# A change to a kernel

A Trainium2 kernel in raw Bass. Each change is traced through the code before it is run; then its result is given, and at the end why.

## The inputs

From the reference program:

~~~python
kernel_name = 'mk_lm_tower_d2_tok_ids256_r4_c89d5e'
~~~

The reference program's inputs, by name, type and shape:

~~~text
x: int32 [128, 128]
L0_tok_embed_table: float32 [25000, 150]
L0_tok_W1: float32 [75, 64]
L0_tok_b1: float32 [64]
L0_tok_W2: float32 [75, 64]
L0_tok_b2: float32 [64]
L0_tok_Wa: float32 [64, 1]
L0_tok_ba: float32 [1]
L0_attn_Wq: float32 [64, 64]
L0_attn_bq: float32 [64]
L0_attn_Wk: float32 [64, 64]
L0_attn_bk: float32 [64]
L0_attn_Wv: float32 [64, 64]
L0_attn_bv: float32 [64]
L0_attn_Wo: float32 [64, 64]
L0_attn_bo: float32 [64]
L0_ffn_ln1_w: float32 [64]
L0_ffn_ln2_w: float32 [64]
L0_ffn_wq: float32 [64, 64]
L0_ffn_wk: float32 [32, 64]
L0_ffn_wv: float32 [32, 64]
L0_ffn_wo: float32 [64, 64]
L0_ffn_router_w: float32 [8, 64]
L0_ffn_w1: float32 [8, 170, 64]
L0_ffn_w2: float32 [8, 64, 170]
L0_ffn_w3: float32 [8, 170, 64]
L1_attn_conv_w: float32 [64, 64, 5]
L1_attn_conv_b: float32 [64]
L1_attn_sqrt_beta: float32 [1, 1, 64]
L1_attn_ln_w: float32 [64]
L1_attn_ln_b: float32 [64]
L1_attn_q_w: float32 [64, 64]
L1_attn_q_b: float32 [64]
L1_attn_k_w: float32 [64, 64]
L1_attn_k_b: float32 [64]
L1_attn_v_w: float32 [64, 64]
L1_attn_v_b: float32 [64]
L1_attn_out_w: float32 [64, 64]
L1_attn_out_b: float32 [64]
L1_attn_gammas: float32 [8, 1, 1]
L1_ffn_attention_mask: float32 [8, 1, 1, 1024]
L1_ffn_wr: float32 [64, 1]
L1_ffn_br: float32 [1]
L1_ffn_w1: float32 [64, 256]
L1_ffn_b1: float32 [256]
L1_ffn_w2: float32 [256, 64]
L1_ffn_b2: float32 [64]
~~~

## The kernel

This version passes the check below. Parts that the changes do not touch are left out, as marked.

~~~python
from contextlib import ExitStack
import concourse.bass as bass
import numpy as np
from concourse import mybir
ALU = mybir.AluOpType
ACT = mybir.ActivationFunctionType
AX = mybir.AxisListType.X
F32 = mybir.dt.float32
BF16 = mybir.dt.bfloat16
I32 = mybir.dt.int32
P = 128
D = 64
GB = 4
W = GB * P
# ... lines 15 to 41 left out
def grouped(ap, width):
    return ap.rearrange("p (g w) -> p g w", w=width)
def over(ap, width):
    return ap[:, :, None].to_broadcast([ap.shape[0], ap.shape[1], width])
class Mem:
    def __init__(self, nc, ctx):
        self.nc, self.ctx, self.sems = nc, ctx, []
    def sb(self, name, shape, dt=F32):
        return self.ctx.enter_context(self.nc.sbuf_tensor(name, shape, dt))
    def ps(self, name, shape, dt=F32):
        return self.ctx.enter_context(self.nc.psum_tensor(name, shape, dt))
# ... lines 53 to 66 left out
def phase_embed_attend(nc, dram, H, ident, gathered, NB):
# ... lines 68 to 70 left out
    NG = NB // GB
# ... lines 72 to 76 left out
    with ExitStack() as ctx:
# ... lines 78 to 80 left out
        nothing = m.sb("nothing", [P, 2], I32)
# ... lines 82 to 119 left out
        S = Signals(m, "a", SLOTS,
                    gpsimd="idx_staged settled bias_added",
                    tensor="rows0_turned rows1_turned projected x_turned y_made v_made scored p_turned attended",
                    scalar="rows0_kept gate_exp0 gate_exp log_var rstd_made xT_kept v_kept p_exp pT_kept",
                    vector="rows1_kept gate_plus gated part0 part1 h0_made stats moments centred yT_kept "
                           "max_made shifted live_made live_row inv_sum inv_live att_made h_made")
# ... lines 126 to 140 left out
        with nc.Block() as block:
# ... lines 142 to 180 left out
            def _(pe):
# ... lines 182 to 194 left out
                def body(unit):
# ... lines 196 to 232 left out
                    if on:
# ... lines 234 to 241 left out
                        done.then_inc(S["v_made"], 1)
                    on, n, u = unit(SCORE)
                    if on:
                        pe.wait_ge(S["yT_kept"], S.now(n))
                        pe.wait_ge(S["shifted"], S.before(n))
# ... lines 247 to 249 left out
                        done.then_inc(S["scored"], 1)
# ... lines 251 to 260 left out
            def _(act):
# ... lines 262 to 265 left out
                nc.scalar.activation(tokw[:, :, D], b_rows[0:KE, 0:2], ACT.Copy).then_inc(folded_sb, 1)
                nc.scalar.activation(qk[:], b_x[0:KX, 0:KX], ACT.Copy, scale=D ** -0.5)\
                    .then_inc(folded_sb, 1)
                nc.scalar.activation(vo[:, 0:D], b_y[0:KX, 0:D], ACT.Copy).then_inc(folded_sb, 1)
                nc.scalar.activation(nba[:], nba[:], ACT.Copy, scale=-1.0).then_inc(folded_sb, 1)
                act.wait_ge(folded_sb, 4)
                act.wait_ge(preset, 2 * SLOTS + 3)
                def body(unit):
                    on, n, u = unit(EXP)
                    if on:
                        act.wait_ge(S["shifted"], S.now(n))
                        nc.scalar.activation(pr[u][:], pr[u][:], ACT.Exp).then_inc(S["p_exp"], 1)
                    on, n, u = unit(CENTRE)
                    if on:
# ... lines 280 to 283 left out
                        nc.scalar.activation(rstd[u][:], rstd[u][:], ACT.Exp, scale=-0.5).then_inc(S["rstd_made"], 1)
                    on, n, u = unit(SCORE)
                    if on:
                        act.wait_ge(S["v_made"], S.now(n))
# ... lines 288 to 306 left out
                    if on:
                        act.wait_ge(S["p_turned"], S.now(n))
                        act.wait_ge(S["attended"], S.past(n))
                        nc.scalar.activation(pT[u][:], b_out[:], ACT.Copy).then_inc(S["pT_kept"], 1)
                    on, n, u = unit(TURN_X)
                    if on:
                        act.wait_ge(S["x_turned"], S.now(n))
                        act.wait_ge(S["scored"], S.past(n))
                        nc.scalar.activation(xT[u][0:D, :], b_x[0:D, :], ACT.Copy).then_inc(S["xT_kept"], 1)
                pipeline(act, body)
            @block.vector
            def _(dve):
# ... lines 319 to 326 left out
                def body(unit):
# ... lines 328 to 337 left out
                    if on:
                        dve.wait_ge(S["y_made"], S.now(n))
                        dve.wait_ge(S["scored"], S.past(n))
# ... lines 341 to 346 left out
                    if on7:
                        dve.wait_ge(S["scored"], S.now(n7))
                        nc.vector.tensor_reduce(mx[u7][:], grouped(b_s[:], P), AX, ALU.max).then_inc(S["max_made"], 1)
# ... lines 350 to 356 left out
                    if on7:
                        dve.wait_ge(S["max_made"], S.now(n7))
                        dve.wait_ge(S["p_turned"], S.past(n7))
                        nc.vector.tensor_tensor(grouped(pr[u7][:], P), grouped(b_s[:], P), over(mx[u7][:], P),
                                                ALU.subtract).then_inc(S["shifted"], 1)
# ... lines 362 to 406 left out
def phase_block_attention(nc, dram, H, rows, logits, sent, ident, NB):
    NH, HD, NKV = 4, 16, 2
    NE = dram["router"].shape[1]
    STRIP = P // NH
    NG = NB // GB
    NQ = 2 * NG
    HALF = W // 2
    KEPT = 6
    PT = 8
    with ExitStack() as ctx:
        m_ = Mem(nc, ctx)
# ... lines 418 to 447 left out
        bS = m_.ps("b_S", [P, 2, 512])
# ... lines 449 to 454 left out
        U = {name: m_.sem(f"b_{name}") for name in
             ("scored", "max_made", "shifted", "exped", "turned", "pT_kept")}
        G = {name: m_.sem(f"bg_{name}") for name in
             ("summed", "mean_made", "centred", "squared", "spread", "log_var", "rstd_made", "x_made", "rstd_sq",
              "msq_made", "log_msq", "rms_made", "xn_made", "x_turned", "xT_kept", "q_made", "q_kept", "k0_made",
              "k0_kept", "k1_made", "k1_kept", "k_made", "v_made", "v_kept", "attended", "attT_kept", "back",
              "inv_sum", "y_made", "y_turned", "yT_kept", "out_made", "x2_made", "h_made", "squared2", "spread2",
              "log_ss", "rms2_made", "flat_half", "flat_made", "flat_turned", "flT_kept", "routed",
# ... lines 463 to 465 left out
        def there(n):
            return 0 <= n < NG
        def after(eng, name, n):
            if n >= 0:
                eng.wait_ge(G[name], min(n, NG - 1) + 1)
# ... lines 471 to 478 left out
        with nc.Block() as block:
# ... lines 480 to 537 left out
            def _(pe):
                pe.wait_ge(ready, READY)
                def scores(K):
                    m, j = K // 2, K % 2
                    s = m % 2
                    if j == 0:
                        pe.wait_ge(G["q_kept"], m + 1)
                        pe.wait_ge(G["k_made"], m + 1)
                    if K >= 1:
                        pe.wait_ge(U["shifted"], K)
                    for e in range(2):
                        nc.tensor.matmul(bS[:, e, :], ident_b[:], hide[:, None, :].to_broadcast([P, GB, P]),
                                         start=True, stop=False)
                    for b in range(GB):
                        half, c = place(b)
                        c = slice(half * HALF + c.start, half * HALF + c.stop)
                        for e in range(2):
                            r = slice(STRIP * (2 * j + e), STRIP * (2 * j + e + 1))
                            last = nc.tensor.matmul(bS[:, e, cols(b)], q[s][r, c], k0[s][r, c], start=False,
                                                    stop=(b == GB - 1))
                    last.then_inc(U["scored"], 1)
                def turn(K, e):
                    w = 2 * K + e
                    pe.wait_ge(U["exped"], K + 1)
# ... lines 562 to 674 left out
            def _(act):
                act.preload_act_table_set("natural_log_exp_and_others")
                act.wait_ge(ready, READY)
                def keep(K, e):
# ... lines 679 to 682 left out
                    nc.scalar.activation(pT[w % PT][:], bT[:], ACT.Copy).then_inc(U["pT_kept"], 1)
                for K in range(FIRST, LAST + 1):
                    m, j = K // 2, K % 2
                    if j == 0:
# ... lines 687 to 694 left out
                        if there(n):
                            act.wait_ge(G["y_turned"], n + 1)
                            after(act, "out_made", n - 1)
                            nc.scalar.activation(yT[:], XB[:, 0, 0:HALF], ACT.Copy).then_inc(G["yT_kept"], 1)
# ... lines 699 to 706 left out
                    else:
                        n = m - 1
                        if there(n):
                            act.wait_ge(G["attended"], n + 1)
                            after(act, "back", n - 1)
                            nc.scalar.activation(attT[:], bO[:], ACT.Copy).then_inc(G["attT_kept"], 1)
                        n = m + 2
                        if there(n):
                            act.wait_ge(G["x_turned"], n + 1)
                            after(act, "v_made", n - 2)
                            nc.scalar.activation(xT[n % 2][:], XA[:, 0, 0:HALF], ACT.Copy).then_inc(G["xT_kept"], 1)
# ... lines 718 to 720 left out
                        if there(n):
                            act.wait_ge(G["flat_turned"], n + 1)
                            after(act, "routed", n - 1)
                            nc.scalar.activation(flT[:], XB[:, 0, :], ACT.Copy).then_inc(G["flT_kept"], 1)
                        n = m + 1
                        if there(n):
                            act.wait_ge(G["v_made"], n + 1)
                            after(act, "attended", n - 2)
                            nc.scalar.activation(
                                v[n % 2][:].rearrange("p (h i) k e -> p h (i k) e", h=2)[:, :, :, 0:HD],
                                halves(XA, 2 * NKV * HD).rearrange("p h (k e) -> p h k e", e=HD), ACT.Copy)\
                                .then_inc(G["v_kept"], 1)
                        if 0 <= K - 1 < NQ:
                            keep(K - 1, 1)
                    if 0 <= K < NQ:
                        act.wait_ge(U["shifted"], K + 1)
                        nc.scalar.activation(pr[K % 2][:], pr[K % 2][:], ACT.Exp).then_inc(U["exped"], 1)
                    if j == 0:
                        n = m + 3
                        if there(n):
# ... lines 741 to 743 left out
                            nc.scalar.activation(rstd[:], ss[:], ACT.Ln, scale=1.0 / D, bias=1e-5)\
                                .then_inc(G["log_var"], 1)
                            act.wait_ge(G["log_var"], n + 1)
                            nc.scalar.activation(rstd[:], rstd[:], ACT.Exp, scale=-0.5).then_inc(G["rstd_made"], 1)
                        n = m - 3
                        if there(n):
                            act.wait_ge(G["spread2"], n + 1)
                            nc.scalar.activation(ss2[:], ss2[:], ACT.Ln, scale=1.0 / D, bias=1e-6)\
                                .then_inc(G["log_ss"], 1)
                            act.wait_ge(G["log_ss"], n + 1)
                            nc.scalar.activation(ss2[:], ss2[:], ACT.Exp, scale=-0.5).then_inc(G["rms2_made"], 1)
                    else:
# ... lines 756 to 761 left out
                        if there(n):
# ... lines 763 to 766 left out
                            nc.scalar.activation(rms[:], rms[:], ACT.Exp, scale=-0.5).then_inc(G["rms_made"], 1)
            @block.vector
            def _(dve):
# ... lines 770 to 782 left out
                def rope(n, dst, bank, table, made, kept):
                    dve.wait_ge(G[made], n + 1)
                    nc.vector.tensor_tensor(dst[:].rearrange("p (h i t) -> p h i t", h=2, t=P),
                                            halves(bank, HALF).rearrange("p h (i t) -> p h i t", t=P),
                                            table[:, None, None, :].to_broadcast([P, 2, 2, P]), ALU.mult)\
                        .then_inc(G[kept], 1)
                for K in range(FIRST, LAST + 1):
                    m, j = K // 2, K % 2
                    if j == 0:
# ... lines 792 to 802 left out
                        if there(n):
                            if n >= 2:
                                dve.wait_ge(U["scored"], 2 * (n - 1))
                            rope(n, q[n % 2], XB, rope_q, "q_made", "q_kept")
                    else:
                        n = m + 1
                        if there(n):
                            if n >= 2:
                                dve.wait_ge(U["scored"], 2 * (n - 1))
# ... lines 812 to 814 left out
                    if 0 <= K < NQ:
                        u = K % 2
                        dve.wait_ge(U["scored"], K + 1)
                        nc.vector.tensor_reduce(mx[u][:].rearrange("p e b -> p (e b)"),
                                                bS[:].rearrange("p e (b t) -> p (e b) t", t=P), AX, ALU.max)\
                            .then_inc(U["max_made"], 1)
                        dve.wait_ge(U["max_made"], K + 1)
                        if K >= 2:
                            dve.wait_ge(U["turned"], 2 * (K - 1))
                        nc.vector.tensor_tensor(pr[u][:].rearrange("p e (b t) -> p (e b) t", t=P),
                                                bS[:].rearrange("p e (b t) -> p (e b) t", t=P),
                                                over(mx[u][:].rearrange("p e b -> p (e b)"), P), ALU.subtract)\
                            .then_inc(U["shifted"], 1)
# ... lines 828 to 861 left out
def phase_experts(nc, dram, rows, logits, slot, sent, back_rows, ident, NB):
    NE = dram["router"].shape[1]
# ... lines 864 to 866 left out
    HALF = P // 2
# ... lines 868 to 871 left out
    with ExitStack() as ctx:
        m = Mem(nc, ctx)
        ln2, rank = m.sb("e_ln2", [P, 1]), m.sb("rank", [P, NE])
        earlier, ones = m.sb("e_earlier", [P, P]), m.sb("e_ones", [P, P])
        tile_start, place = m.sb("e_tile_start", [P, NT]), m.sb("e_place", [P, 1])
        ex, tie, pick, both, first = [m.sb(f"e_{name}", [P, NB, NE]) for name in ("ex", "tie", "pick", "both", "first")]
# ... lines 878 to 893 left out
        bX = [m.ps(f"e_X{u}", [P, 512]) for u in range(2)]
        b1, b3 = m.ps("e_h1", [P, 2, 512]), m.ps("e_h3", [P, 2, 512])
        bY, bB = m.ps("e_Y", [P, 512]), m.ps("e_B", [P, 512])
        loaded, preset, route = m.sem("e_loaded"), m.sem("e_preset"), m.sem("e_route")
        shifted, exped, counted, summed = [m.sem(f"e_{name}") for name in ("shifted", "exped", "counted", "summed")]
# ... lines 899 to 910 left out
        def there(i):
            return 0 <= i < NT
        with nc.Block() as block:
# ... lines 914 to 968 left out
            def _(pe):
# ... lines 970 to 997 left out
                def output(i):
# ... lines 999 to 1003 left out
                    for e in range(2):
                        r = slice(e * HALF, (e + 1) * HALF)
                        nc.tensor.matmul(bY[r, 0:TILE], w[:, e, :], hd[:, e, :], start=True, stop=False)
                    for e in range(2):
                        r = slice(e * HALF, (e + 1) * HALF)
# ... lines 1009 to 1028 left out
            def _(act):
                act.preload_act_table_set("natural_log_exp_and_others")
                act.wait_ge(shifted, 1)
                nc.scalar.activation(ex[:], ex[:], ACT.Exp).then_inc(exped, 1)
                act.preload_act_table_set("silu_and_others")
                act.wait_ge(loaded, 16 * LOADS)
                def keep_x(i):
# ... lines 1036 to 1038 left out
                    nc.scalar.activation(xT[i % 2][:], bX[i % 2][:, 0:TILE], ACT.Copy, scale=ln2[:, 0:1])\
                        .then_inc(xT_kept, 1)
                keep_x(0)
                for i in range(NT + 1):
# ... lines 1043 to 1053 left out
                    if there(i - 1):
# ... lines 1055 to 1057 left out
                        nc.scalar.activation(yT[(i - 1) % 2][:], bY[:, 0:TILE], ACT.Copy).then_inc(yT_kept, 1)
            @block.vector
            def _(dve):
# ... lines 1061 to 1068 left out
                nc.vector.tensor_tensor(ex[:], logits[:], over(top[:], NE), ALU.subtract).then_inc(shifted, 1)
# ... lines 1070 to 1095 left out
                dve.wait_ge(exped, 1)
                step(nc.vector.tensor_reduce(total[:], ex[:], AX, ALU.add))
                step(nc.vector.tensor_tensor(ex[:], ex[:], both[:], ALU.mult))
                step(nc.vector.tensor_reduce(top[:], ex[:], AX, ALU.add))
                step(nc.vector.scalar_tensor_tensor(top[:], total[:], 1e-9, top[:], ALU.mult, ALU.add))
                step(nc.vector.reciprocal(top[:], top[:]))
                step(nc.vector.tensor_tensor(ex[:], ex[:], over(top[:], NE), ALU.mult))
                step(nc.vector.tensor_tensor(tie[:], ex[:], first[:], ALU.mult))
                step(nc.vector.tensor_tensor(ex[:], ex[:], tie[:], ALU.subtract))
                step(nc.vector.tensor_reduce(rows[:, :, 2 * D], tie[:], AX, ALU.add))
                step(nc.vector.tensor_reduce(rows[:, :, 2 * D + 1], ex[:], AX, ALU.add))
# ... lines 1107 to 1147 left out
def phase_decay_attention(nc, dram, H, slot, back_rows, ident, NB):
# ... lines 1149 to 1152 left out
    PADT = TAPS - 1
    HALF = P // 2
    SEG = 3 * P
    NG = NB // GB
# ... lines 1157 to 1163 stand in the diff
        wv, wout = m_.sb("d_wv", [P, P]), m_.sb("d_wout", [P, P])
        conv, beta, keep = m_.sb("d_conv", [P, TAPS, P]), m_.sb("d_beta", [P, P]), m_.sb("d_keep", [P, P])
        diag, tapsum = m_.sb("d_diag", [P, P]), m_.sb("d_tapsum", [P, TAPS * 2])
        convb, biassum = m_.sb("d_convb", [P, D]), m_.sb("d_biassum", [P, 1])
# ... lines 1168 to 1173 left out
        pos, posg = m_.sb("d_pos", [P, SEG]), m_.sb("d_posg", [P, NH, SEG])
        cont = m_.sb("d_cont", [P, 2 * SEG])
        hide_f, hide = m_.sb("d_hide_f", [P, SEG]), m_.sb("d_hide", [P, SEG], BF16)
# ... lines 1177 to 1180 left out
        hc, sq, xn = [m_.sb(f"d_{name}", [P, GB, D]) for name in ("hc", "sq", "xn")]
        moe = [m_.sb(f"d_moe{u}", [P, GB, D]) for u in range(KEEP_M)]
        zb, sq2, hn = [m_.sb(f"d_{name}", [P, GB, D]) for name in ("zb", "sq2", "hn")]
        xT = m_.sb("d_xT", [P, 2, PADT + P])
        hT, hTr = m_.sb("d_hT", [P, 2 * P]), m_.sb("d_hTr", [P, SEG])
        qT = [m_.sb(f"d_qT{u}", [P, 2, 4 * P]) for u in range(KEEP_Q)]
        kT = [m_.sb(f"d_kT{u}", [P, 2, 2 * P]) for u in range(KEEP_Q)]
        v = [m_.sb(f"d_v{u}", [P, 6, NH, STRIP]) for u in range(KEEP_V)]
        mx, mx2 = [[m_.sb(f"d_{name}{u}", [P, 2, 2, 2]) for u in range(2)] for name in ("mx", "mx2")]
        rtot = [m_.sb(f"d_rtot{u}", [P, 2, 2, 2]) for u in range(2)]
        ex = [m_.sb(f"d_ex{u}", [P, 2, SEG]) for u in range(2)]
# ... lines 1192 to 1207 stand in the diff
             ("joined", "summed", "mean_made", "centred", "squared", "spread", "log_var", "rstd_made", "xn_made", "biased",
              "zb_made", "squared2", "spread2", "log_var2", "rstd2_made", "hn_made", "x_turned", "h_turned", "xT_kept",
              "hT_kept", "hTr_kept", "filtered", "q_made", "q_kept", "k_made", "k_kept", "v_made", "v_kept", "y_turned",
              "yT_kept", "out_made", "h_made")}
        LOADS = 18
        READY = 14
        FIRST, LAST = -24, NQ + 8
        def there(n):
            return 0 <= n < NG
        def step_there(K):
            return 0 <= K < NQ
        def quad_there(i):
            return 0 <= i < NQ // 2
        def after(eng, name, n):
            if n >= 0:
                eng.wait_ge(G[name], min(n, NG - 1) + 1)
        def long(tile):
            return tile[:, :, 0:2 * P].rearrange("p e (g t) -> p e g t", t=P)
        def short(tile):
            return tile[:, :, 2 * P:SEG].rearrange("p e (g t) -> p e g t", t=HALF)
        def wide(small, which, width):
            return small[:, which][:, :, :, None].to_broadcast([P, 2, 2, width])
        with nc.Block() as block:
# ... lines 1231 to 1238 left out
            def _(pool):
                pool.wait_ge(ready, READY)
                for K in range(FIRST, LAST + 1):
                    m, j = K // PAIRS, K % PAIRS
                    if step_there(K - 1):
                        u, d, h = (K - 1) % 2, (K - 1) % KEEP_D, 2 * ((K - 1) % PAIRS)
                        pool.wait_ge(U["scanned"], K)
                        if K - 1 >= KEEP_D:
                            pool.wait_ge(U["weighed"], K - KEEP_D)
                        pool.tensor_tensor(decay[d][:], later[u][:, 0:2 * SEG].rearrange("p (e s) -> p e s", e=2),
                                           posg[:, h:h + 2, :], ALU.mult).then_inc(U["placed"], 1)
                        pool.wait_ge(U["inv_total"], 2 * K)
                        pool.wait_ge(U["placed"], K)
                        pool.tensor_tensor(long(decay[d]), long(decay[d]), wide(rtot[u], 1, P), ALU.mult)
                        pool.tensor_tensor(short(decay[d]), short(decay[d]), wide(rtot[u], 0, HALF), ALU.mult)\
                            .then_inc(U["scaled"], 1)
# ... lines 1255 to 1261 left out
                    if step_there(K - 2):
                        u, w = (K - 2) % 2, (K - 2) % KEEP_P
                        pool.wait_ge(U["max2_made"], 2 * (K - 1))
                        pool.tensor_tensor(long(p2[w]), long(p2[w]), wide(mx2[u], 1, P), ALU.subtract)
                        pool.tensor_tensor(short(p2[w]), short(p2[w]), wide(mx2[u], 0, HALF), ALU.subtract)\
                            .then_inc(U["shifted2"], 1)
                    n = m + 5
                    if j == 2 and there(n):
                        pool.wait_ge(fetched[n % KEEP_M], 16 * GB * (n // KEEP_M + 1))
# ... lines 1271 to 1283 stand in the diff
                            after(pool, "squared", n - 1)
                            pool.tensor_scalar(mean[:], mean[:], 1.0 / D, None, ALU.mult).then_inc(G["mean_made"], 1)
                            pool.wait_ge(G["mean_made"], n + 1)
                            pool.tensor_tensor(hc[:], H[:, n * GB:(n + 1) * GB, :], over(mean[:], D), ALU.subtract)\
# ... lines 1288 to 1307 left out
            def _(pe):
                pe.wait_ge(loaded, 16 * LOADS)
                nc.tensor.matmul(X0[0:3, :], lnb[:], wqk[:], start=True, stop=True)
# ... lines 1311 to 1314 left out
                def scores(K, bank):
                    m, j = K // PAIRS, K % PAIRS
                    s, c = m % KEEP_Q, j // 2
                    for e in range(2):
                        nc.tensor.matmul(bank[:, e, 0:SEG], ident_b[:], hide[:], start=True, stop=False)
                    for g, S in ((0, 1), (1, 1), (0, 0), (1, 0)):
                        cols = slice(g * P, (g + 1) * P) if S else slice(2 * P + g * HALF, 2 * P + (g + 1) * HALF)
                        keys = slice(g * P + (0 if S else HALF), (g + 1) * P)
                        for e in range(2):
                            r = slice(STRIP * (j % 2 * 2 + e), STRIP * (j % 2 * 2 + e) + 2 * HD)
                            last = nc.tensor.matmul(bank[:, e, cols],
                                                    qT[s][r, c, (2 * g + S) * P:(2 * g + S + 1) * P],
                                                    kT[s][r, c, keys], start=False, stop=(g == 1 and S == 0))
                    return last
                def turn(K, e):
# ... lines 1330 to 1335 left out
                    for t in range(3):
                        last = nc.tensor.transpose(bT[:, t * P:(t + 1) * P], p2[K % KEEP_P][:, e, t * P:(t + 1) * P],
                                                   ident[:])
                    last.then_inc(U["turned"], 1)
                def values(i):
# ... lines 1341 to 1346 left out
                    def weigh_values(g, S):
                        rows = slice(0, P) if S else slice(g * HALF, (g + 1) * HALF)
                        for side in range(2):
                            b = 2 * g + side
                            at = (g * P if S else 2 * P) + side * HALF
                            for e in range(QUAD):
                                last = nc.tensor.matmul(bO[e * STRIP:(e + 1) * STRIP,
                                                           b * P + S * HALF:b * P + (S + 1) * HALF],
                                                        vs[rows, b if S else GB + side, QUAD * c + e, :],
                                                        pT[(QUAD * i + e) % KEEP_T][rows, at:at + HALF],
# ... lines 1357 to 1375 left out
                for K in range(FIRST, LAST + 1):
                    m, j = K // PAIRS, K % PAIRS
# ... lines 1378 to 1380 left out
                    if step_there(K - 3):
# ... lines 1382 to 1391 left out
                    if j == 2:
                        if there(m + 1):
                            pe.wait_ge(G["q_kept"], 2 * (m + 2))
                            pe.wait_ge(G["hTr_kept"], m + 2)
                            for g in range(2):
                                nc.tensor.matmul(X0[:, g * P:(g + 1) * P], hTr[:, g * P:(g + 1) * P], wv[:],
                                                 start=True, stop=True)
                            nc.tensor.matmul(X0[:, 2 * P:SEG], hTr[:, 2 * P:SEG], wv[:], start=True, stop=True)\
                                .then_inc(G["v_made"], 1)
# ... lines 1401 to 1409 left out
                                                    start=True, stop=True)
                        last.then_inc(G["out_made"], 1)
                    if step_there(K + 1):
                        if (K + 1) % PAIRS == 0:
# ... lines 1414 to 1425 stand in the diff
                        pe.wait_ge(G["hTr_kept"], m + 2)
                        after(pe, "zb_made", m + 2)
                        after(pe, "h_made", m - 3)
                        project(X1, 1, hTr[:, 0:2 * P]).then_inc(G["k_made"], 1)
                    if j == 3:
                        if there(m + 3):
                            pe.wait_ge(G["xn_made"], m + 4)
                            after(pe, "v_kept", m + 1)
                            turn_pairs(X0, 0, xn, "x_turned")
                        if there(m + 2):
                            pe.wait_ge(G["hn_made"], m + 3)
                            after(pe, "v_kept", m + 1)
                            turn_pairs(X0, 2 * P, hn, "h_turned")
                    if K % 2 and quad_there(i):
                        pe.wait_ge(Q["attT_kept"], i + 1)
                        if step_there(K - 3):
                            pe.wait_ge(U["pT_kept"], 2 * (K - 2))
                        if i >= 1:
                            pe.wait_ge(Q["y_made"], i)
                        for b in range(GB):
# ... lines 1446 to 1455 stand in the diff
                act.wait_ge(loaded, 16 * LOADS)
                act.wait_ge(softened, 2)
                nc.scalar.activation(gab[:], gab[:], ACT.Exp, scale=-1.0).then_inc(softened, 1)
                act.wait_ge(softened, 3)
                nc.scalar.activation(gab[:], gab[:], ACT.Ln, bias=1.0).then_inc(softened, 1)
                act.wait_ge(ready, READY)
                def keep_turned(K, e):
# ... lines 1463 to 1466 left out
                    nc.scalar.activation(pT[w % KEEP_T][:], bT[:, 0:SEG], ACT.Exp).then_inc(U["pT_kept"], 1)
                def reciprocal_deviation(out, spread, eps, n, log_done, made):
                    nc.scalar.activation(out[:], spread[:], ACT.Ln, scale=1.0 / D, bias=eps).then_inc(G[log_done], 1)
                    act.wait_ge(G[log_done], n + 1)
                    nc.scalar.activation(out[:], out[:], ACT.Exp, scale=-0.5).then_inc(G[made], 1)
# ... lines 1472 to 1477 stand in the diff
                            act.wait_ge(Q["back"], i)
                        nc.scalar.activation(attT[:], bO[:], ACT.Copy).then_inc(Q["attT_kept"], 1)
                    if step_there(K - 3):
                        keep_turned(K - 3, 0)
                    if j == 1:
# ... lines 1483 to 1487 left out
                        n = m + 2
                        if there(n):
                            act.wait_ge(G["zb_made"], n + 1)
                            after(act, "spread2", n - 1)
# ... lines 1492 to 1498 stand in the diff
                        u = (K - 1) % KEEP_D
                        act.wait_ge(U["scaled"], K)
# ... lines 1501 to 1514 stand in the diff
                                                     ACT.Copy, scale=half[:, side:side + 1]).then_inc(G["q_kept"], 1)
                    if j == 1:
                        n = m + 1
# ... lines 1518 to 1524 stand in the diff
                        if there(n):
                            act.wait_ge(G["spread2"], n + 1)
                            after(act, "hn_made", n - 1)
                            reciprocal_deviation(rstd2, ss2, 1e-12, n, "log_var2", "rstd2_made")
# ... lines 1529 to 1533 left out
                    if j == 2:
                        n = m + 1
                        if there(n):
                            act.wait_ge(G["v_made"], n + 1)
                            if n >= KEEP_V:
                                act.wait_ge(Q["attended"], 2 * (n - KEEP_V + 1))
                            nc.scalar.activation(v[n % KEEP_V][:].rearrange("p b h e -> p (b h) e")[:, :, 0:HD],
                                                 grouped(X0[:, 0:SEG], HD), ACT.Copy).then_inc(G["v_kept"], 1)
                        n = m - 2
                        if there(n):
                            act.wait_ge(G["y_turned"], n + 1)
                            after(act, "out_made", n - 1)
                            nc.scalar.activation(yT[:], X1[:, 0:2 * P], ACT.Copy).then_inc(G["yT_kept"], 1)
                    if j == 3:
                        n = m + 3
                        if there(n):
# ... lines 1550 to 1552 left out
                            after(act, "filtered", n - 1)
                            nc.scalar.activation(xT[:, :, PADT:], grouped(X0[:, 0:2 * P], P), ACT.Copy)\
                                .then_inc(G["xT_kept"], 1)
                        n = m + 2
# ... lines 1557 to 1564 stand in the diff
                steps = [0]
                def link(ins):
                    steps[0] += 1
                    ins.then_inc(chain, 1)
# ... lines 1569 to 1579 left out
                taps = grouped(conv[:].rearrange("p t o -> p (t o)"), D)
# ... lines 1581 to 1587 left out
                link(nc.vector.tensor_tensor(bqk[:], X0[0:3, :], bqk[:], ALU.add))
# ... lines 1589 to 1609 left out
                nc.vector.tensor_tensor(posg[:], pos[:, None, :].to_broadcast([P, NH, SEG]), over(gam[:], SEG), ALU.mult)\
# ... lines 1611 to 1626 left out
                for K in range(FIRST, LAST + 1):
                    m, j = K // PAIRS, K % PAIRS
                    if step_there(K):
                        u = K % 2
                        dve.wait_ge(U["scored"], K + 1)
                        if K >= 2:
                            dve.wait_ge(U["exped"], K - 1)
# ... lines 1634 to 1653 stand in the diff
                            dve.wait_ge(U["shifted2"], K - 3)
                        nc.vector.tensor_reduce(mx2[u][:, 1], long(p2[w]), AX, ALU.max).then_inc(U["max2_made"], 1)
                        nc.vector.tensor_reduce(mx2[u][:, 0], short(p2[w]), AX, ALU.max).then_inc(U["max2_made"], 1)
                    if j == 1:
# ... lines 1658 to 1666 left out
                            nc.vector.tensor_reduce(ss2[:], sq2[:], AX, ALU.add).then_inc(G["spread2"], 1)
                    if step_there(K):
                        u = K % 2
                        dve.wait_ge(U["exped"], K + 1)
# ... lines 1671 to 1677 stand in the diff
                            dve.wait_ge(U["scaled"], K - 1)
                        sums = later[u][:, 1:1 + 2 * SEG].rearrange("p (e s) -> p e s", e=2)
                        nc.vector.reciprocal(rtot[u][:, 1], long(sums)[:, :, :, P - 1]).then_inc(U["inv_total"], 1)
                        nc.vector.reciprocal(rtot[u][:, 0], short(sums)[:, :, :, HALF - 1]).then_inc(U["inv_total"], 1)
# ... lines 1682 to 1694 left out
                    if j == 0:
                        n = m + 2
                        if there(n):
                            dve.wait_ge(G["filtered"], n + 1)
                            after(dve, "hn_made", n - 1)
                            nc.vector.tensor_tensor(zb[:], grouped(X1[:, 0:2 * P], D),
                                                    convb[:, None, :].to_broadcast([P, GB, D]), ALU.add)\
                                .then_inc(G["zb_made"], 1)
                    if j == 3:
                        n = m - 2
                        if there(n):
# ... lines 1706 to 1708 left out
                            nc.vector.tensor_tensor(hs, grouped(X1[:, 0:2 * P], D), hs, ALU.add).then_inc(G["h_made"], 1)
# ... lines 1710 to 1716 left out
def phase_selected_mlp(nc, dram, out, H, ident, NB):
# ... lines 1718 to 1720 left out
    NG = NB // GB
    FULL = 16
    NF = NB // FULL
    PAIRS = GB // 2
    AHEAD = 2
    with ExitStack() as ctx:
# ... lines 1727 to 1736 left out
        xT = [m.sb(f"g_xT{u}", [P, PAIRS * P]) for u in range(2)]
        hid = [m.sb(f"g_hid{u}", [P, NC, 2, PAIRS * P]) for u in range(2)]
# ... lines 1739 to 1743 left out
        bA = [m.ps(f"g_A{u}", [P, 512]) for u in range(2)]
        bB = [m.ps(f"g_B{u}", [P, 512]) for u in range(2)]
        bH = [m.ps(f"g_H{u}", [P, 2, 512]) for u in range(2)]
# ... lines 1747 to 1749 left out
        scaled, weighted, residual = m.sem("g_scaled"), m.sem("g_weighted"), m.sem("g_residual")
        weighed, shifted = m.sem("g_weighed"), m.sem("g_shifted")
# ... lines 1752 to 1768 left out
        with nc.Block() as block:
# ... lines 1770 to 1785 left out
            def _(pool):
                pool.wait_ge(loaded, 16 * LOADS)
                for n in range(NG):
                    if n * GB % FULL == 0:
                        pool.wait_ge(rstd_made, n * GB // FULL + 1)
                    pool.tensor_tensor(group(X, n), group(X, n), over(rstd[:, n * GB:(n + 1) * GB], D), ALU.mult)\
                        .then_inc(scaled, 1)
                    pool.wait_ge(scaled, n + 1)
                    if n >= 2:
                        pool.wait_ge(weighed, n - 1)
# ... lines 1796 to 1803 left out
            def _(pe):
                pe.wait_ge(loaded, 16 * LOADS)
                def turn(n):
                    pe.wait_ge(scaled, n + 1)
                    if n >= 2:
                        pe.wait_ge(xT_kept, n - 1)
                    for i in range(PAIRS):
# ... lines 1811 to 1813 left out
                def hidden(n):
# ... lines 1815 to 1817 left out
                    for c in range(NC):
                        for half in range(2):
                            r = slice(half * D, (half + 1) * D)
                            last = nc.tensor.matmul(bH[n % 2][:, half, c * PAIRS * P:(c + 1) * PAIRS * P],
# ... lines 1822 to 1834 left out
                for n in range(NG):
                    if n == SELECT - 1:
                        pe.wait_ge(shifted, 1)
# ... lines 1838 to 1853 left out
            def _(act):
                act.preload_act_table_set("natural_log_exp_and_others")
                for k in range(NF):
# ... lines 1857 to 1861 left out
                    if k >= 1:
                        back = slice((k - 1) * FULL, k * FULL)
                        act.wait_ge(spread, k)
                        nc.scalar.activation(rstd[:, back], squares[:, back], ACT.Ln, scale=1.0 / D, bias=1e-5)\
                            .then_inc(log_var, 1)
                        act.wait_ge(log_var, k)
                        nc.scalar.activation(rstd[:, back], rstd[:, back], ACT.Exp, scale=-0.5).then_inc(rstd_made, 1)
                back = slice((NF - 1) * FULL, NF * FULL)
                act.wait_ge(spread, NF)
                nc.scalar.activation(rstd[:, back], squares[:, back], ACT.Ln, scale=1.0 / D, bias=1e-5)\
                    .then_inc(log_var, 1)
                act.wait_ge(log_var, NF)
                nc.scalar.activation(rstd[:, back], rstd[:, back], ACT.Exp, scale=-0.5).then_inc(rstd_made, 1)
                act.preload_act_table_set("gelu_apprx_tanh_and_others")
                act.wait_ge(loaded, 16 * LOADS)
                def keep(n):
# ... lines 1878 to 1880 left out
                    nc.scalar.activation(xT[n % 2][:], bA[n % 2][:, 0:PAIRS * P], ACT.Copy).then_inc(xT_kept, 1)
                keep(0)
                for n in range(NG):
# ... lines 1884 to 1888 left out
                    for c in range(NC):
                        nc.scalar.activation(hid[n % 2][:, c], bH[n % 2][:, :, c * PAIRS * P:(c + 1) * PAIRS * P],
                                             ACT.Gelu_apprx_tanh, bias=b1[:, c:c + 1]).then_inc(activated, 1)
            @block.vector
            def _(dve):
# ... lines 1894 to 1908 left out
                def weigh(n):
                    dve.wait_ge(weighted, n + 1)
                    nc.vector.tensor_reduce(weight[:, n * GB:(n + 1) * GB], xw[n % 2][:], AX, ALU.add)\
                        .then_inc(weighed, 1)
                def keep_y(n):
                    dve.wait_ge(out_made, n + 1)
                    nc.vector.tensor_tensor(group(Y, n), grouped(bB[n % 2][:, 0:GB * D], D),
# ... lines 1916 to 1921 left out
                def choose(n):
                    nth = top8[:, (TOPK - 1) % 8:(TOPK - 1) % 8 + 1]
                    if n == REDUCED:
                        dve.wait_ge(weighed, NG)
                        nc.vector.tensor_scalar(weight[:], weight[:], br[:, 0:1], None, ALU.add).then_inc(shifted, 1)
# ... lines 1927 to 1967 left out
def tower(nc, dram, out, NB):
    NE = dram["router"].shape[1]
# ... lines 1970 to 1993 left out
def lay_out(inputs):
# ... lines 1995 to 2031 left out
    NE, HID = g["L0_ffn_w1"].shape[:2]
# ... lines 2033 to 2035 left out
    for k, both in enumerate(pairs):
# ... lines 2037 to 2054 left out
        both = np.zeros((P, P), np.float32)
# ... lines 2056 to 2059 left out
        both = np.zeros((2, D, 2, 4, 4, 8), np.float32)
# ... lines 2061 to 2096 left out
def kernel(**inputs):
# ... lines 2098 to 2101 left out
    NB = laid["tokens"].shape[1]
# ... lines 2103 to 2110 left out
~~~

## The check

Each version is built for the chip and then run in the instruction-level simulator with its race detector on. The run must end, and the outputs must be finite and agree with the reference within bounds. A version can fail by a data race, a semaphore race, a deadlock, NaN or inf, wrong values, a read of memory that it has not written, or a refusal by the build. The simulator fills memory that was never written with NaN and refuses most reads of bytes that still belong to an earlier tile.

## Change 1, to the kernel above

~~~diff
--- before.py
+++ after.py
@@ -1157,7 +1157,7 @@
     PAIRS = NH // 2
     NQ = NG * PAIRS
     KEEP_V, KEEP_P, KEEP_T, KEEP_M = 3, 3, 8, 2
-    KEEP_Q, KEEP_D = 3, 3
+    KEEP_Q, KEEP_D, KEEP_S = 3, 3, 3
     with ExitStack() as ctx:
         m_ = Mem(nc, ctx)
         wqk = m_.sb("d_wqk", [P, 4 * P])
@@ -1192,16 +1192,18 @@
         decay = [m_.sb(f"d_decay{u}", [P, 2, SEG]) for u in range(KEEP_D)]
         later = [m_.sb(f"d_later{u}", [P, 1 + 2 * SEG]) for u in range(2)]
         p2 = [m_.sb(f"d_p2{u}", [P, 2, SEG]) for u in range(KEEP_P)]
+        sc = [m_.sb(f"d_sc{u}", [P, 2, SEG]) for u in range(KEEP_S)]
         pT = [m_.sb(f"d_pT{u}", [P, SEG]) for u in range(KEEP_T)]
         attT, inv = m_.sb("d_attT", [P, W]), m_.sb("d_inv", [P, GB, QUAD])
         y, yT = [m_.sb(f"d_y{u}", [P, GB, D]) for u in range(2)], m_.sb("d_yT", [P, 2 * P])
-        bS, bR = [m_.ps(f"d_{name}", [P, 2, 512]) for name in ("S", "R")]
+        bS, bE = m_.ps("d_S", [P, 2, 512]), m_.ps("d_E", [P, 1024])
+        inner = bE[:, 0:2 * SEG]
         bT, bO, X0, X1 = [m_.ps(f"d_{name}", [P, 512]) for name in ("T", "O", "X0", "X1")]
         loaded, ready, chain = m_.sem("d_loaded"), m_.sem("d_ready"), m_.sem("d_chain")
         folded, softened, carried = m_.sem("d_folded"), m_.sem("d_softened"), m_.sem("d_carried")
         fetched = [m_.sem(f"d_fetched{u}") for u in range(KEEP_M)]
         U = {name: m_.sem(f"d_{name}") for name in
-             ("scored", "rescored", "max_made", "shifted", "exped", "scanned", "inv_total", "placed", "scaled", "log_done",
+             ("scored", "copied", "max_made", "shifted", "exped", "scanned", "inv_total", "placed", "scaled", "log_done",
               "root_done", "decay_made", "weighed", "max2_made", "shifted2", "turned", "pT_kept")}
         Q = {name: m_.sem(f"dq_{name}") for name in ("near_done", "attended", "attT_kept", "back", "inv_sum", "y_made")}
         G = {name: m_.sem(f"dg_{name}") for name in
@@ -1271,13 +1273,6 @@
                         hs = H[:, n * GB:(n + 1) * GB, :]
                         pool.tensor_tensor(hs, hs, moe[n % KEEP_M][:], ALU.add).then_inc(G["joined"], 1)
                     if j == 0:
-                        n = m + 1
-                        if there(n):
-                            pool.wait_ge(G["hT_kept"], n + 1)
-                            after(pool, "v_made", n - 1)
-                            pool.tensor_copy(grouped(hTr[:, 0:2 * P], P), grouped(hT[:], P)[:, :, ::-1])
-                            pool.tensor_copy(grouped(hTr[:, 2 * P:SEG], HALF), grouped(hT[:], P)[:, :, HALF - 1::-1])\
-                                .then_inc(G["hTr_kept"], 1)
                         n = m + 3
                         if there(n):
                             pool.wait_ge(G["summed"], n + 1)
@@ -1414,12 +1409,13 @@
                             pe.wait_ge(G["q_kept"], 2 * ((K + 1) // PAIRS + 1))
                             pe.wait_ge(G["k_kept"], (K + 1) // PAIRS + 1)
                         if K >= 0:
-                            pe.wait_ge(U["shifted"], 2 * (K + 1))
+                            pe.wait_ge(U["copied"], K + 1)
                         scores(K + 1, bS).then_inc(U["scored"], 1)
                     if step_there(K - 3):
                         turn(K - 3, 1)
                     if j == 0 and there(m + 1):
                         pe.wait_ge(G["hT_kept"], m + 2)
+                        pe.wait_ge(G["hTr_kept"], m + 2)
                         after(pe, "v_kept", m)
                         project(X0, 0, hT[:]).then_inc(G["q_made"], 1)
                     if j == 1 and there(m + 1):
@@ -1446,10 +1442,6 @@
                             cols = slice(b * P, (b + 1) * P)
                             last = nc.tensor.transpose(bT[:, cols], attT[:, cols], ident[:])
                         last.then_inc(Q["back"], 1)
-                    if step_there(K - 1):
-                        if K >= 2:
-                            pe.wait_ge(U["weighed"], K - 1)
-                        scores(K - 1, bR).then_inc(U["rescored"], 1)
             @block.scalar
             def _(act):
                 act.preload_act_table_set("natural_log_exp_and_others")
@@ -1472,6 +1464,11 @@
                 for K in range(FIRST, LAST + 1):
                     m, j = K // PAIRS, K % PAIRS
                     i = (K - 5) // 2
+                    if step_there(K - 2):
+                        act.wait_ge(U["root_done"], K - 1)
+                        act.wait_ge(U["scanned"], min(K, NQ))
+                        nc.scalar.activation(inner, decay[(K - 2) % KEEP_D][:].rearrange("p e s -> p (e s)"), ACT.Exp,
+                                             scale=-1.0).then_inc(U["decay_made"], 1)
                     if K % 2 and quad_there(i):
                         act.wait_ge(Q["attended"], i + 1)
                         if i >= 1:
@@ -1492,7 +1489,10 @@
                             nc.scalar.activation(sq2[:], zb[:], ACT.Square).then_inc(G["squared2"], 1)
                     if step_there(K):
                         act.wait_ge(U["shifted"], 2 * (K + 1))
-                        nc.scalar.activation(ex[K % 2][:], ex[K % 2][:], ACT.Exp).then_inc(U["exped"], 1)
+                        nc.scalar.activation(sc[K % KEEP_S][:], bS[:, :, 0:SEG], ACT.Copy).then_inc(U["copied"], 1)
+                        if K >= 2:
+                            act.wait_ge(U["weighed"], K - 1)
+                        nc.scalar.activation(inner, ex[K % 2][:].rearrange("p e s -> p (e s)"), ACT.Exp).then_inc(U["exped"], 1)
                     if step_there(K - 3):
                         keep_turned(K - 3, 1)
                     if step_there(K - 1):
@@ -1501,14 +1501,12 @@
                         nc.scalar.activation(decay[u][:], decay[u][:], ACT.Ln, bias=1e-18).then_inc(U["log_done"], 1)
                         act.wait_ge(U["log_done"], K)
                         nc.scalar.activation(decay[u][:], decay[u][:], ACT.Exp, scale=0.5).then_inc(U["root_done"], 1)
-                        act.wait_ge(U["root_done"], K)
-                        nc.scalar.activation(decay[u][:], decay[u][:], ACT.Exp, scale=-1.0).then_inc(U["decay_made"], 1)
                     if j == 0:
                         n = m + 1
                         if there(n):
                             act.wait_ge(G["q_made"], n + 1)
                             if n >= KEEP_Q:
-                                act.wait_ge(U["rescored"], PAIRS * (n - KEEP_Q + 1))
+                                act.wait_ge(U["scored"], PAIRS * (n - KEEP_Q + 1))
                             for side in range(2):
                                 out = grouped(qT[n % KEEP_Q][:].rearrange("p c x -> p (c x)"), P)
                                 nc.scalar.activation(out[:, :, side * HALF:(side + 1) * HALF], grouped(X0[:], HALF),
@@ -1518,7 +1516,7 @@
                         if there(n):
                             act.wait_ge(G["k_made"], n + 1)
                             if n >= KEEP_Q:
-                                act.wait_ge(U["rescored"], PAIRS * (n - KEEP_Q + 1))
+                                act.wait_ge(U["scored"], PAIRS * (n - KEEP_Q + 1))
                             nc.scalar.activation(kT[n % KEEP_Q][:].rearrange("p c x -> p (c x)"), X1[:], ACT.Copy)\
                                 .then_inc(G["k_kept"], 1)
                         n = m + 2
@@ -1557,8 +1555,11 @@
                         if there(n):
                             act.wait_ge(G["h_turned"], n + 1)
                             after(act, "q_made", n - 1)
-                            after(act, "hTr_kept", n - 1)
                             nc.scalar.activation(hT[:], X0[:, 2 * P:4 * P], ACT.Copy).then_inc(G["hT_kept"], 1)
+                            after(act, "v_made", n - 1)
+                            nc.scalar.activation(grouped(hTr[:, 0:2 * P], P), grouped(X0[:, 2 * P:4 * P], P)[:, :, ::-1], ACT.Copy)
+                            nc.scalar.activation(grouped(hTr[:, 2 * P:SEG], HALF), grouped(X0[:, 2 * P:4 * P], P)[:, :, HALF - 1::-1],
+                                                 ACT.Copy).then_inc(G["hTr_kept"], 1)
             @block.vector
             def _(dve):
                 dve.wait_ge(loaded, 16 * LOADS)
@@ -1634,20 +1635,18 @@
                         nc.vector.tensor_reduce(mx[u][:, 1], long(bS), AX, ALU.max).then_inc(U["max_made"], 1)
                         nc.vector.tensor_reduce(mx[u][:, 0], short(bS), AX, ALU.max).then_inc(U["max_made"], 1)
                         dve.wait_ge(U["max_made"], 2 * K + 1)
-                        if K >= 2:
-                            dve.wait_ge(U["scanned"], K - 1)
                         nc.vector.tensor_tensor(long(ex[u]), long(bS), wide(mx[u], 1, P), ALU.subtract)\
                             .then_inc(U["shifted"], 1)
                         dve.wait_ge(U["max_made"], 2 * K + 2)
                         nc.vector.tensor_tensor(short(ex[u]), short(bS), wide(mx[u], 0, HALF), ALU.subtract)\
                             .then_inc(U["shifted"], 1)
                     if step_there(K - 2):
-                        u, w, d = K % 2, (K - 2) % KEEP_P, (K - 2) % KEEP_D
-                        dve.wait_ge(U["rescored"], K - 1)
+                        u, w = K % 2, (K - 2) % KEEP_P
+                        dve.wait_ge(U["copied"], K - 1)
                         dve.wait_ge(U["decay_made"], K - 1)
                         if K - 2 >= KEEP_P:
                             dve.wait_ge(U["turned"], 2 * (K - 1 - KEEP_P))
-                        nc.vector.scalar_tensor_tensor(p2[w][:], decay[d][:], 1e-5, bR[:, :, 0:SEG],
+                        nc.vector.scalar_tensor_tensor(p2[w][:], inner.rearrange("p (e s) -> p e s", e=2), 1e-5, sc[(K - 2) % KEEP_S][:],
                                                        ALU.max, ALU.mult).then_inc(U["weighed"], 1)
                         dve.wait_ge(U["weighed"], K - 1)
                         if K - 2 >= 2:
@@ -1671,7 +1670,7 @@
                         if K >= 2:
                             dve.wait_ge(U["placed"], K - 1)
                         nc.vector.tensor_tensor_scan(later[u][:, 1:1 + 2 * SEG], cont[:],
-                                                     ex[u][:].rearrange("p e s -> p (e s)"), 0.0, ALU.mult, ALU.add)\
+                                                     inner, 0.0, ALU.mult, ALU.add)\
                             .then_inc(U["scanned"], 1)
                         dve.wait_ge(U["scanned"], K + 1)
                         if K >= 2:
~~~

### Trace

1. Hunks in order.
- Constants: KEEP_S = 3.
- Buffers: `sc[0..2]` is added, [P,2,384] fp32, 3 × 3072 = 9216 bytes per partition. `bR` becomes `bE` [P,1024], and `inner = bE[:, 0:768]`. Semaphore `rescored` becomes `copied`.
- Pool: the two `hTr` copies and their `hT_kept`/`v_made` waits go.
- PE: `scores(K+1)` waits `copied` K+1 instead of `shifted`. `q_made` also waits `hTr_kept`. The second `scores(K-1, bR)` goes, with its `weighed` wait.
- ACT head: exp(-decay) of step K-2 goes into `inner`, after `root_done` K-1 and `scanned` min(K, NQ).
- ACT at step K: bS is copied to `sc[K%3]`, then, for K >= 2, wait `weighed` K-1, then exp(ex) goes into `inner`.
- ACT: the in-place decay exp goes. The qT/kT reuse waits now name `scored`. `hTr` is written on ACT, reversed out of X0.
- DVE: the `scanned` wait before the subtract goes. The weigh reads `inner` and `sc`. The scan reads `inner`.

2. PSUM space and operands. bS takes 2 banks, bE 2, and bT, bO, X0, X1 one each: 8 in total. `inner` spans both bE banks; ACT and VectorE may access PSUM, both with 4-byte elements. The scan takes `cont` from SBUF and `inner` from PSUM. The weigh takes `inner` from PSUM and `sc` from SBUF. Each has only one PSUM tensor, within the limit of the Trainium skill's page on PSUM. The SBUF total cannot be formed from the printed lines.

3. Are the bS reads finished before it is overwritten? The ACT copy of step K waits `shifted` 2(K+1), so both DVE subtracts have finished and the engines do not share the bank. PE's scores(K+1) waits `copied` K+1, so the copy has finished too. That chain is complete.

4. Could `sc` be overwritten early? The copy at K=3 fills slot 0, which held step 0. The weigh of step 0 runs in DVE trip 2, followed by `dve.wait_ge(U["weighed"], 1)`. The subtracts of trip 3 come later, and ACT waits `shifted` 8 for them. The same holds for any K. The reader waits `copied` K-1, which step K-2's copy supplies.

5. `ex` reuse. The removed `scanned` wait protected the scan's read of `ex`, but the scan now reads `inner`. The remaining reader is ACT's exp, and DVE still has `dve.wait_ge(U["exped"], K - 1)` from K=2 on.

6. `inner` in the first trips. K=0: ACT writes exp(ex0), and scan 0 waits `exped` 1. K=1: ACT has no head block and no `weighed` wait. Can exp(ex1) overtake scan 0? It waits `shifted` 4; those subtracts follow DVE's `dve.wait_ge(U["scanned"], 1)` of trip 0, so it cannot. K=2: the head waits `scanned` 2, then writes decay of step 0. DVE weighs on `decay_made` 1, and exp(ex2) waits `weighed` 1.

7. `inner` in a middle trip, K=10. The head waits `scanned` 10 (scan of step 9) and writes decay of step 8. DVE waits `decay_made` 9, and its weigh brings `weighed` to 9. ACT waits `weighed` 9, writes exp(ex10), and scan 10 reads it. At K=11 the head waits `scanned` 11. The four uses alternate properly; the separation of decay(8) from decay(9) rests on the `weighed` wait inside `if step_there(K)`.

8. `inner` in the last trips. At K=NQ-1 the head writes decay(NQ-3), `weighed` NQ-2 is awaited, exp(ex) is written and scan NQ-1 reads it. At K=NQ the head waits `root_done` NQ-1 and `scanned` NQ, writes decay(NQ-2), and raises `decay_made` to NQ-1. DVE trip NQ starts the weigh of step NQ-2, reading `inner`, and that raises `weighed` to NQ-1. In ACT trip NQ, `step_there(NQ)` is false, so `act.wait_ge(U["weighed"], K - 1)` is skipped. At K=NQ+1 `step_there(NQ-1)` holds, and the head waits `root_done` NQ and `scanned` min(NQ+1, NQ) = NQ. It then overwrites `inner` with decay(NQ-1).

9. Does anything else order that write after the weigh of NQ-2?
- `scanned` NQ comes from DVE trip NQ-1, before the weigh.
- `root_done` NQ is ACT's own, behind `scaled` NQ. Pool raises that after `inv_total` 2NQ (DVE trip NQ-1). Its reuse wait is `weighed` NQ-3. Pool's `max2_made` wait for step NQ-2 stands after `scaled` in the same trip.
- `keep_turned(NQ-3, ...)` concerns step NQ-3, whose shift followed `max2_made` 2(NQ-2), raised in DVE trip NQ-1.
- In trip NQ, j is 0 and m is NG, so the `n = m + 1` block is off. NQ is even, so the attT block is off too. The turn of NQ-2, which does depend on this weigh, is kept in ACT trip NQ+1 only after the head.

No edge is left. ACT writes and DVE reads the same bytes of both bE banks without order. In usual timing ACT's two `keep_turned` activations, Ln and Exp may outlast the weigh, but that is duration, not a wait.

10. `decay` slots. Pool writing step K-1 waits `weighed` K-3, which follows `decay_made` of step K-4, the slot's former holder. The late exp from `decay` is covered.

11. `hTr` and X0. ACT trip j==3 writes hT after `q_made` n-1, and hTr after `v_made` n-1, which PE issues at j==2 of the same m. Both read X0 after `h_turned`. PE's next write to X0 at j==0 waits `hTr_kept` m+2. PE's k and v products wait `hTr_kept` as well. Slices `::-1` and `HALF-1::-1` give [P,2,128] and [P,2,64], matching their outputs.

12. qT/kT reuse. For n=3, `scored` 4 means all four steps of group 0 are done (PAIRS 4, from the j values). With the second scores gone, no later reader exists.

13. Cycle check. PE's scores(K+1) needs ACT's copy K, which needs scores(K), issued one PE trip earlier. ACT's exp(ex K) needs weigh K-2, which needs ACT's own earlier head. ACT's wait on turn(K-3, 1) is met after scores(K+1), whose `copied` precedes it. Where `values` is called is left out, but it is not in the printed part after scores(K+1), so no cycle appears.

14. Weighing. The steady loop is properly closed, and no deadlock, wrong operand or wrong count was found. The one fault is at the tail: the head exp of trip NQ+1 against the weigh of step NQ-2, once the `weighed` wait has dropped out with `step_there(K)`. It is missing on every schedule, so the race detector is expected to report it; values would probably stay right otherwise. The forecast is a data race on `bE`.

Verdict before the run: it fails with a data race (chance of passing: 17 in 100).

### Result

The version failed with a data race.

~~~text
PsumBankConflict: PSUM bank conflict (core 0): Activation WRITE(d_E) and the earlier DVE READ(d_E) both use PSUM bank 2, partitions 0-31, and nothing orders them: the earlier instruction is DVE instruction #3298 and engine Activation is only synchronized with DVE instructions through #3296.
Prior Instruction I-33099 : DVE TensorScalarPtr wait:S[d_turned]>=248 out=[dt.float32@d_p20_set:[[768, 128], [1, 768]]] in=[dt.float32@d_E_set:[[1024, 128], [1, 768]], 0.00001, dt.float32@d_sc0_set:[[768, 128], [1, 768]]] op0=AluOpType.max reverse0=False op1=AluOpType.mult reverse1=False apply_transpose=False is_tensor_scalar_addr=False is_scalar_tensor_tensor=True is_tensor_tensor_scan=False negate_second_output=False  update:S[d_weighed]++1
Current Instruction I-29327 : ACT Activation wait:S[d_scanned]>=128 out=[dt.float32@d_E_set:[[1024, 128], [1, 768]]] in=[dt.float32@d_decay1_set:[[768, 128], [1, 768]], 0, -1, 0] func=ActivationFunctionType.Exp  update:S[d_decay_made]++1
~~~

## Trying a fix

Steps 8 and 9 found this fault. The message's `d_turned` 248 is 2(K-4), so DVE trip 128 weighs step 126, with `d_p20` and `d_sc0`. ACT's `d_scanned` 128 is NQ, and `d_decay1` holds step 127, so its write is the head of trip 129.

~~~diff
--- before.py
+++ after.py
@@ -1468,4 +1468,6 @@
                         act.wait_ge(U["root_done"], K - 1)
                         act.wait_ge(U["scanned"], min(K, NQ))
+                        if K >= 3:
+                            act.wait_ge(U["weighed"], K - 2)
                         nc.scalar.activation(inner, decay[(K - 2) % KEEP_D][:].rearrange("p e s -> p (e s)"), ACT.Exp,
                                              scale=-1.0).then_inc(U["decay_made"], 1)
~~~

Before writing decay of step K-2, the head now waits for the weigh of step K-3; in trip 129 that is `weighed` 127, raised by the weigh of step 126. That weigh needs `decay_made` 127 from the head of trip 128, so no cycle arises. Earlier trips already waited for this count before exp(ex). The new risk is a second fault behind the first, perhaps around X0 and `hTr`, whose neighbouring lines are partly left out. Chance of passing: 86 in 100.

The patched version passed the check.

The pass confirms that `weighed` K - 2 closes the tail race, in the simulator; the patched version was not run on a chip. It cures the fault and gives up nothing of the change. For K from 3 to NQ the wait repeats order that `scanned` K already carries, so it adds order in trip NQ+1 alone. Waiting `weighed` K - 1 before leaving ACT trip NQ, outside `if step_there(K)`, should also do by the same order; that form was not run.

## Why change 1 failed

The deciding rule is the message's: two engines use one PSUM bank and partitions with no order between them. Before the change the decay exp worked in place in `decay` and exp(ex) in `ex`, so no ACT exp wrote what the weigh read from PSUM. The Trainium skill's PSUM page says that a ScalarE write meeting a VectorE read in one bank and quadrant raises `PSUM_COLLISION` and mostly gives the reader wrong data, so a chip's result is at risk if the two overlap.

The trace in hindsight. Steps 8 and 9 decided it, naming the exact pair. One clause is false: step 7 says that the separation of decay(8) from decay(9) rests on the `weighed` wait inside `if step_there(K)`. The K = 11 head's `scanned` 11 gives it too, because DVE issues scan 10 after `dve.wait_ge(U["weighed"], 9)`; the ACT wait is needed to keep exp(ex10) off decay(8). At the tail the `min(K, NQ)` cap removes this second cover as well. Step 14's "values would probably stay right" is a guess on timing, not run. The patched version's pass agrees with steps 3 to 6 and 10 to 13 in the simulator: no second race, deadlock or illegal operand was reported there. Step 2 could not form the SBUF total, and step 13 rested on left-out lines for `values`; the build and the pass settle both for the checker.

To carry over. When one buffer takes over several pipelined uses, check the drain trips: a wait under the guard of one stage vanishes while a later stage still writes and reads the buffer.
